# A change to a kernel

A Trainium2 kernel in raw Bass. Each change is traced through the code before it is run; then its result is given, and at the end why.

## The inputs

From the reference program:

~~~python
kernel_name = 'mk_gps_d2_gnn_r8_f0ffe3'
~~~

The reference program's inputs, by name, type and shape:

~~~text
x: float32 [3125, 512]
src: int32 [53125]
dst: int32 [53125]
edge_attr_32: float32 [53125, 32]
edge_attr_4: float32 [53125, 4]
L0_gnn_Wk: float32 [512, 512]
L0_gnn_bk: float32 [512]
L0_gnn_Wq: float32 [512, 512]
L0_gnn_bq: float32 [512]
L0_gnn_Wv: float32 [512, 512]
L0_gnn_bv: float32 [512]
L0_gnn_Wff: float32 [512, 512]
L0_gnn_bff: float32 [512]
L0_mix_qkv_w: float32 [1536, 512]
L0_mix_qkv_b: float32 [1536]
L0_mix_out_w: float32 [512, 512]
L0_mix_out_b: float32 [512]
L0_mix_ln_gamma: float32 [512]
L0_mix_ln_beta: float32 [512]
L0_ffn_Wg: float32 [512, 8]
L0_ffn_bg: float32 [8]
L0_ffn_W1: float32 [8, 512, 256]
L0_ffn_b1: float32 [8, 256]
L0_ffn_W2: float32 [8, 256, 512]
L0_ffn_b2: float32 [8, 512]
L1_gnn_W_pre0: float32 [128, 128]
L1_gnn_b_pre0: float32 [128]
L1_gnn_W_pre1: float32 [128, 128]
L1_gnn_W_nd0: float32 [128, 128]
L1_gnn_b_nd0: float32 [128]
L1_gnn_W_nd1: float32 [128, 128]
L1_gnn_W_g1: float32 [256, 256]
L1_gnn_b_g1: float32 [256]
L1_gnn_W_g2: float32 [256, 256]
L1_gnn_b_g2: float32 [256]
L1_gnn_W_f1: float32 [32, 32]
L1_gnn_W_f2: float32 [32, 512]
L1_gnn_W_s1: float32 [384, 32]
L1_gnn_W_s2: float32 [32, 512]
L1_gnn_W_o0: float32 [128, 128]
L1_gnn_b_o0: float32 [128]
L1_gnn_W_o1: float32 [128, 128]
L1_mix_W_qkv: float32 [1536, 512]
L1_mix_W_proj: float32 [512, 512]
L1_mix_b_proj: float32 [512]
L1_ffn_Wg: float32 [512, 16]
L1_ffn_bg: float32 [16]
L1_ffn_We: float32 [16, 512, 512]
L1_ffn_be: float32 [16, 512]
~~~

## The kernel

This version passes the check below. Parts that the changes do not touch are left out, as marked.

~~~python
from contextlib import ExitStack
import concourse.bass as bass
from concourse import mybir
F32 = mybir.dt.float32
I32 = mybir.dt.int32
I16 = mybir.dt.int16
BF16 = mybir.dt.bfloat16
F16 = mybir.dt.float16
ALU = mybir.AluOpType
ACT = mybir.ActivationFunctionType
AX = mybir.AxisListType.X
RMAX = bass.bass_isa.ReduceOp.max
P = 128
N = 3125
D = 512
NT = -(-N // P)
# ... lines 17 to 19 left out
ET = -(-E // (P * EU)) * EU
EB = ET // EU
EH = EU // 2
U = 5
NB = NT // U
H = 8
# ... lines 26 to 33 left out
NX0 = 8
# ... lines 35 to 57 left out
def need(eng, sem, value):
    if isinstance(value, int) and value <= 0:
        return
    eng.wait_ge(sem, value)
# ... lines 62 to 74 left out
class Stage:
# ... lines 76 to 85 left out
    def sb(self, name, shape, dt=F32):
        return self.ctx.enter_context(self.nc.sbuf_tensor(f"{self.name}_{name}", shape, dt))
    def ps(self, name, shape, dt=F32):
        return self.ctx.enter_context(self.nc.psum_tensor(f"{self.name}_{name}", shape, dt))
# ... lines 90 to 92 left out
class Steps:
    def __init__(self, eng, sem, per_pass):
        self.eng, self.sem, self.per_pass, self.base, self.k = eng, sem, per_pass, 0, 0
    def begin(self, i):
        self.base, self.k = i * self.per_pass, 0
    def did(self, ins):
        self.k += 1
        ins.then_inc(self.sem, 1)
    def wait(self):
        self.eng.wait_ge(self.sem, self.base + self.k)
    def end(self):
        assert self.k == self.per_pass, (self.k, self.per_pass)
def norm_factors(vec, s_step, at, keep, tmp, eps=1e-5):
# ... lines 106 to 132 left out
def sort_keys(vec, s_k, s_key, s_cnt, s_member, sort, keep):
# ... lines 134 to 143 left out
    def first_members():
        mine = slice(0, U)
# ... lines 146 to 148 left out
    def rank(g):
# ... lines 150 to 172 left out
    def place(c):
# ... lines 174 to 204 left out
def front0(nc, io, keep):
    with Stage(nc, "f0") as s:
# ... lines 207 to 212 left out
        xn, xh, xnT, xhT = s.sb("xn", [P, 2, D]), s.sb("xh", [P, 2, D]), s.sb("xnT", [P, 3, D]), s.sb("xhT", [P, 2, D])
# ... lines 214 to 219 left out
        sort.mine, tmp = s.sb("mine", [P, 1]), s.sb("tmp", [P, 2, U])
# ... lines 221 to 226 left out
        s_xn, s_xh, s_tp, s_xT, s_xhT, s_mm, s_rows = (s.sem(n) for n in (
# ... lines 228 to 240 left out
        s_mix, s_y, s_e, s_el, s_v, s_kv, s_q, s_end = (s.sem(n) for n in (
# ... lines 242 to 248 left out
        with nc.Block() as block:
            @block.sync
            def _(sp):
# ... lines 252 to 277 left out
                def tables(i):
                    for j in range(U):
# ... lines 280 to 287 left out
                        for w in range(3):
                            sp.wait_ge(s_rows, 3 * n + w + 1)
                            out, mine = (io["q_rows"], io["kv_rows"], io["kv_rows"])[w][P * n:P * (n + 1), 0:D], rows[:, w, 0:D]
                            if w == 2:
                                out = io["kv_rows"][P * n:P * (n + 1), D:D + ACCW].rearrange("p (k c) -> p k c", k=2)
                                mine = rows[:, 2, :].rearrange("p (k c) -> p k c", k=2)
# ... lines 294 to 339 left out
            def _(vec):
# ... lines 341 to 345 left out
                keys, first_members, rank, totals, bases, place, placed, reached, owners = sort_keys(vec, s_k, s_key, s_cnt0, s_member, sort, keep)
# ... lines 347 to 372 left out
                def norms(n):
# ... lines 374 to 379 left out
                    if n >= SHARED:
                        vec.wait_ge(s_xn, n + 1)
                        vec.wait_ge(s_res, n)
                        vec.tensor_tensor(keep.X[:, n, :], keep.X[:, n, :], xn[:, n % 2, :], ALU.add).then_inc(s_res, 1)
# ... lines 384 to 427 left out
                def tables(i):
                    for j in range(U):
# ... lines 430 to 432 left out
                        for w in range(3):
# ... lines 434 to 439 left out
                            mine, add = rows[:, w, 0:D], (acc[w][:], bias[:, w, :])
                            if w == 2:
                                mine = rows[:, 2, :].rearrange("p (k c) -> p k c", k=2)[:, :, 0:D // 2]
                                add = (x.rearrange("p (k c) -> p k c", k=2) for x in add)
                            vec.tensor_tensor(mine, *add, ALU.add).then_inc(s_rows, 1)
                written_out(NB, tables)
                vec.wait_ge(s_b, 48)
                def mix_sums(b):
# ... lines 448 to 450 left out
                    vec.tensor_tensor(y[:, 0, :].rearrange("p (c n) -> p c n", c=KC),
                                      acc[0][:].rearrange("p (c n) -> p c n", c=KC),
                                      bq[:].unsqueeze(2).broadcast_to([P, KC, P]), ALU.add).then_inc(s_y, 1)
                    vec.wait_ge(s_mix, 3 * b + 2)
                    vec.tensor_tensor(y[:, 1, :], acc[1][:], bkv[:, 0, :], ALU.add).then_inc(s_y, 1)
                def mix_values(b):
                    vec.wait_ge(s_mix, 3 * b + 3)
                    vec.tensor_tensor(v[:, :, 0:P], acc[2][:].rearrange("p (c n) -> p c n", c=KC),
                                      bkv[:, 1, :].rearrange("p (c n) -> p c n", c=KC), ALU.add).then_inc(s_v, 1)
                def mix_elu(b, last):
                    vec.wait_ge(s_e, 4 * b + 2)
                    vec.scalar_tensor_tensor(y[:, 0, :], y[:, 0, :], 0.0, e[:, 0, :], ALU.max, ALU.add).then_inc(s_el, 1)
                    vec.wait_ge(s_e, 4 * b + 4)
# ... lines 464 to 491 left out
            def _(act):
# ... lines 493 to 496 left out
                def twice_normed(n):
                    act.wait_ge(s_xn, n + 1)
                    act.wait_ge(s_v1, NORM * (n // U + 1))
                    need(act, s_tp, 2 * (n - 1))
                    act.activation(xh[:, n % 2, :], xn[:, n % 2, :], ACT.Copy, scale=keep.rstd2[:, n:n + 1]).then_inc(s_xh, 1)
                def members(a):
# ... lines 503 to 507 left out
                    mine = sort.member[:, U * a:U * (a + 1)]
                    act.activation(mine, mine, ACT.Relu, scale=-1.0, bias=1.0).then_inc(s_member, 1)
# ... lines 510 to 515 left out
                def tables(i):
                    for j in range(U):
                        n = U * i + j
                        act.wait_ge(s_tp, 2 * n + 1)
# ... lines 520 to 523 left out
                        act.wait_ge(s_tp, 2 * n + 2)
# ... lines 525 to 540 left out
                def mix(b):
                    for k in range(2):
                        act.wait_ge(s_y, 2 * b + k + 1)
                        need(act, s_el, 2 * (b - 1) + k + 1)
                        act.activation(e[:, k, :], y[:, k, :], ACT.Relu, scale=-1.0).then_inc(s_e, 1)
                        act.wait_ge(s_e, 4 * b + 2 * k + 1)
                        act.activation(e[:, k, :], e[:, k, :], ACT.Exp, scale=-1.0).then_inc(s_e, 1)
# ... lines 548 to 557 left out
            def _(pe):
# ... lines 559 to 561 left out
                def transposes(n):
                    pe.wait_ge(s_xn, n + 1)
# ... lines 564 to 567 left out
                    ins.then_inc(s_tp, 1)
# ... lines 569 to 573 left out
                    ins.then_inc(s_tp, 1)
# ... lines 575 to 628 left out
                def sums(b, last):
                    pe.wait_ge(s_v, b + 1)
# ... lines 631 to 663 left out
def attend0(nc, io, keep):
    with Stage(nc, "s0") as s:
        R, NL, T, VH = 14, 4, 3, H // 2
# ... lines 667 to 684 left out
        s_g = [s.sem(f"gathered{k}") for k in range(R)]
# ... lines 686 to 703 left out
        with nc.Block() as block:
# ... lines 705 to 733 left out
            def _(pool):
                def gather(t):
# ... lines 736 to 739 left out
                    ).then_inc(s_g[t % R], 16)
                def message(t):
                    pool.wait_ge(s_exp, t // 4 + 1)
                    pool.wait_ge(s_g[t % R], 16 * (t // R + 1))
                    rows = half(t, 0)[:, 0:D // 2].rearrange("p (h d) -> p h d", h=VH)
                    pool.tensor_tensor(rows, rows, weights(t, 0).unsqueeze(2).broadcast_to([P, VH, DH]), ALU.mult).then_inc(s_first, 1)
# ... lines 746 to 753 left out
            def _(vec):
                vec.memset(ones1[:], 1.0).then_inc(s_const, 1)
                vec.tensor_scalar(nident, keep.ident[:], -DH ** -0.5, None, ALU.mult).then_inc(s_const, 1)
# ... lines 757 to 760 left out
                def product(t):
                    vec.wait_ge(s_g[t % R], 16 * (t // R + 1))
                    vec.wait_ge(s_mm, t + 1)
                    vec.tensor_tensor(kv[:, t % R, 0:D], pq[t % 2][:], kv[:, t % R, 0:D], ALU.mult).then_inc(s_prod, 1)
                def score(t):
                    vec.wait_ge(s_prod, t + 1)
                    need(vec, s_exp, t // 4 - 3)
                    vec.tensor_reduce(scores(t), by_head(kv[:, t % R, 0:D]), AX, ALU.add).then_inc(s_att, 1)
                def mask(g):
                    vec.wait_ge(s_att, 4 * (g + 1))
                    scores = att[:, g % 4, 0:4 * H].rearrange("p (a h) -> p a h", a=4)
                    vec.tensor_tensor(scores, scores, empty[:, 4 * g:4 * g + 4].unsqueeze(2).broadcast_to([P, 4, H]), ALU.add).then_inc(s_mask, 1)
                def lane_maxima(g):
                    vec.wait_ge(s_mask, g + 1)
                    vec.reduce_max(att[:, (g + 1) % 4, 4 * H:4 * H + 1], att[:, g % 4, :], AX).then_inc(s_col, 1)
                def lowest(g):
                    vec.wait_ge(s_max, g + 1)
                    vec.tensor_reduce(low[:, g % 4:g % 4 + 1], pz[:, 0:P], AX, ALU.min).then_inc(s_low, 1)
# ... lines 779 to 781 left out
                def add(t, node):
# ... lines 783 to 785 left out
                    mine = keep.acc[:, node, :].rearrange("p (k c) -> p k c", k=2)
# ... lines 787 to 819 left out
            def _(act):
# ... lines 821 to 840 left out
                def exps(g):
                    act.wait_ge(s_shift, g + 1)
                    for t in range(4 * g, 4 * g + 4):
                        act.wait_ge(s_g[t % R], 16 * (t // R + 1))
                    first, wrap = 4 * g % R, min(4, R - 4 * g % R)
                    for a, b, at in ((0, wrap, first), (wrap, 4, 0)):
                        if a < b:
                            out = kv[:, at:at + b - a, D:D + ACCW].rearrange("p t (k c) -> p t k c", k=2)[:, :, :, D // 2:HW]
                            mine = att[:, g % 4, H * a:H * b].rearrange("p (t k h) -> p t k h", k=2, h=VH)
                            ins = act.activation(out, mine, ACT.Exp, bias=shift[:, g % 4:g % 4 + 1], scale=DH ** -0.5)
                    ins.then_inc(s_exp, 1)
                    if g > 0:
                        need(act, s_add, 4 * (g - 4) + 1)
                        act.activation(fade[:, g % 4:g % 4 + 1], low[:, (g - 1) % 4:(g - 1) % 4 + 1], ACT.Exp,
                                       bias=low[:, g % 4:g % 4 + 1], scale=-1.0).then_inc(s_fade, 1)
                def message(t):
                    act.wait_ge(s_exp, t // 4 + 1)
                    act.wait_ge(s_g[t % R], 16 * (t // R + 1))
# ... lines 859 to 862 left out
                def soften(i, k):
# ... lines 864 to 870 left out
                    elif k == 2:
                        act.wait_ge(s_soft, 3 * i + 1)
                        act.activation(soft, soft, ACT.Exp, scale=-1.0).then_inc(s_soft, 1)
# ... lines 874 to 897 left out
            def _(pe):
# ... lines 899 to 926 left out
                def sums(t):
# ... lines 928 to 932 left out
                    mine = same[:, t // 4 % T, t % 4, :]
# ... lines 934 to 963 left out
        ins = pe.transpose(bank[:, P * c:P * (c + 1)], kv[:, c, 0:P], ident[:])
# ... lines 965 to 968 left out
        ins = pe.matmul(bank[:, cols], ksum[:, c, :], q[:, cols], start=True, stop=True)
# ... lines 970 to 974 left out
def merge0(nc, io, keep):
    with Stage(nc, "g0") as s:
# ... lines 977 to 988 left out
        with nc.Block() as block:
            @block.sync
            def _(sp):
                def x_back(n):
                    sp.wait_ge(s_agg, n + 1)
                    sp.dma_start(keep.X[:, n, :], io["x1"][P * n:P * (n + 1), :]).then_inc(s_back[n % U], 16)
# ... lines 995 to 1002 left out
            def _(pool):
# ... lines 1004 to 1008 left out
                for n in range(NT):
                    pool.wait_ge(s_back[n % U], 16 * (n // U + 1))
                    pool.tensor_tensor(keep.X[:, n, :], keep.X[:, n, :], extra[:, 0, :], ALU.add).then_inc(s_res, 1)
            @block.vector
            def _(vec):
                st = Steps(vec, s_st, 2)
                def norm_edges(i, j):
                    n = U * i + j
                    st.begin(n)
                    sums = keep.acc[:, n, :].rearrange("p (k c) -> p k c", k=2)
                    den = sums[:, :, D // 2:HW]
                    st.did(vec.scalar_tensor_tensor(z[:, 0, :].rearrange("p (k h) -> p k h", k=2), den, 0.0, den, ALU.is_equal, ALU.add))
                    st.wait()
                    st.did(vec.reciprocal(z[:, 1, :], z[:, 0, :]))
# ... lines 1023 to 1027 left out
                def divide_queries(i, j):
                    n = U * i + j
                    vec.wait_ge(s_zq, n + 1)
                    vec.reciprocal(zq[:, n % 2, :], zq[:, n % 2, :]).then_inc(s_rq, 1)
                    vec.wait_ge(s_rq, n + 1)
                    vec.tensor_tensor(q[:, j, :], q[:, j, :], zq[:, n % 2, :], ALU.mult).then_inc(s_q, 1)
                def add(i, j):
# ... lines 1035 to 1037 left out
                    vec.tensor_tensor(keep.X[:, n, :], keep.X[:, n, :], pout[n % 2][:], ALU.add).then_inc(s_x, 1)
                    vec.wait_ge(s_x, n + 1)
                    vec.bn_stats(keep.stats[:, n, :], keep.X[:, n, :])
# ... lines 1041 to 1081 left out
            def _(pe):
# ... lines 1083 to 1087 left out
                def turn(i, j):
# ... lines 1089 to 1091 left out
                    for c in range(KC):
                        cols = slice(P * c, P * (c + 1))
                        ins = pe.transpose(tpa[n % 2][:, cols], a[:, j, cols], keep.ident[:])
                    ins.then_inc(s_ta, 1)
                turn_kv(pe, keep.kv, keep.ident, pk[1]).then_inc(s_kv, 1)
# ... lines 1097 to 1121 left out
def norm_rows(nc, io, keep, name):
    with Stage(nc, name) as s:
        tmp = s.sb("tmp", [P, 2, NT])
        s_v, s_r = s.sem("steps"), s.sem("roots")
        with nc.Block() as block:
            @block.vector
            def _(vec):
                at = norm_factors(vec, s_v, 0, keep, tmp)
                vec.wait_ge(s_r, 1)
                vec.reciprocal(keep.rstd[:], keep.rstd[:]).then_inc(s_v, 1)
                vec.wait_ge(s_v, at + 1)
            @block.scalar
            def _(act):
                act.wait_ge(s_v, STATS)
                act.activation(keep.rstd[:], keep.rstd[:], ACT.Sqrt).then_inc(s_r, 1)
def gates0(nc, io, keep):
    with Stage(nc, "r0") as s:
        RING = 2 * U
        GW = U * P // 2
        xn = s.sb("xn", [P, RING, D])
        wg, bg, lower8 = s.sb("wg", [P, KC, NX0]), s.sb("bg", [NX0, 1]), s.sb("lower8", [P, NX0 * NX0])
        upper, ones, zero = s.sb("upper", [P, P]), s.sb("ones", [P, P]), s.sb("zero", [P, 1])
        numbers, tokens = s.sb("numbers", [P, P]), s.sb("tokens", [P, NT])
        lgT = s.sb("lgT", [NX0, NP])
        g = s.sb("g", [P, NT, NX0])
        m = s.sb("m", [P, NT])
        place, pick, part = s.sb("place", [P, NT, NX0]), s.sb("pick", [P, 2, NT, NX0]), s.sb("part", [P, 2, NT, NX0])
        chosen, count = s.sb("chosen", [P, NX0, NT]), s.sb("count", [P, NX0, NT])
        upto, total, base, size, start = (s.sb(n, [P, w]) for n, w in (
            ("upto", NX0 + 1), ("total", NX0), ("base", NX0), ("size", NX0), ("start", NX0)))
        padded, rows = s.sb("padded", [P, NX0], I32), s.sb("rows", [P, 2, NT], I32)
        pos, row, tile = (s.sb(n, [P, 2, NT]) for n in ("pos", "row", "tile"))
        reached, owner = s.sb("reached", [1, XO, NX0]), s.sb("owner", [1, XO])
        with ExitStack() as early:
            xT = early.enter_context(nc.sbuf_tensor("r0_xT", [P, 2, KC, U * P], F32))
        rank, eq = s.sb("rank", [P, NT, NX0 * NX0]), s.sb("eq", [P, NT, NX0 * NX0])
        here, mine = s.sb("here", [P, RING, P]), s.sb("mine", [P, RING, XS])
        tp = [s.ps(f"tp{k}", [P, D]) for k in range(U)]
        pl = s.ps("pl", [NX0, D])
        pg = s.ps("pg", [P, NT * NX0])
        pc = s.ps("pc", [P, D])
        s_w, s_up, s_xn, s_tp, s_xT, s_l, s_lT, s_g, s_e, s_v = (s.sem(n) for n in (
            "weights", "constants", "normed", "transposed", "xT", "logits", "logitsT", "turned", "exps", "steps"))
# ... lines 1165 to 1170 stand in the diff
                sp.dma_start(wg[:], io["wg0"].rearrange("(c p) n -> p c n", p=P)).then_inc(s_w, 16)
                sp.dma_start(bg[:], io["bg0"][:, :]).then_inc(s_w, 16)
                sp.dma_start(lower8[:], io["lower8"][:, :]).then_inc(s_w, 16)
                sp.dma_start(upper[:], io["upper"][:, :]).then_inc(s_up, 16)
                sp.dma_start(numbers[:], io["numbers"][:, :]).then_inc(s_up, 16)
                sp.dma_start(tokens[:], io["tokens"][:, :]).then_inc(s_up, 16)
                for n in range(NT):
                    sp.wait_ge(s_xn, n + 1)
                    sp.dma_start(io["xn"][P * n:P * (n + 1), :], xn[:, n % RING, :]).then_inc(s_row[n % RING], 16)
                for e in range(NX0):
                    sp.dma_start(keep.w1[:, e], io["w1"][e].rearrange("(c p) n -> p c n", p=P)).then_inc(s_x, 16)
                for e in range(NX0):
                    sp.dma_start(keep.w2[:, e], io["w2"][e].rearrange("(c p) n -> p c n", p=P)).then_inc(s_x, 16)
                sp.dma_start(keep.b1[:].rearrange("p e n -> p (e n)"), io["b1"][0].partition_broadcast(P)).then_inc(s_x, 16)
                sp.dma_start(keep.b2[:].rearrange("p e n -> p (e n)"), io["b2"][0].partition_broadcast(P)).then_inc(s_x, 16)
                for k in range(RING):
                    sp.wait_ge(s_row[k], 16 * len(range(k, NT, RING)))
                sp.wait_ge(s_x, 16 * (2 * NX0 + 2))
            @block.vector
# ... lines 1190 to 1230 stand in the diff
                for k in range(2):
                    at.did(vec.tensor_scalar(pick[:, k], place[:], float(k), None, ALU.is_equal))
                at.wait()
                flat = "p e t -> p (e t)"
                at.did(vec.tensor_tensor_scan(count[:].rearrange(flat), chosen[:].rearrange(flat),
                                              zero[:].broadcast_to([P, NX0 * NT]), 0.0, ALU.add, ALU.add))
                at.did(vec.memset(upto[:, 0:1], 0.0))
                at.wait()
                at.did(vec.tensor_copy(upto[:, 1:NX0 + 1], count[:, :, NT - 1]))
                at.wait()
                vec.tensor_tensor(total[:], upto[:, 1:NX0 + 1], upto[:, 0:NX0], ALU.subtract).then_inc(s_total, 1)
                vec.wait_ge(s_cnt, 1)
                at.did(vec.tensor_scalar(padded[:], pc[:, NX0:2 * NX0], P - 1.0, None, ALU.add))
                at.did(vec.tensor_tensor(base[:], pc[:, 0:NX0], upto[:, 0:NX0], ALU.subtract))
                at.wait()
                at.did(vec.tensor_scalar(padded[:], padded[:], -P, None, ALU.bitwise_and))
                at.wait()
                at.did(vec.tensor_copy(size[:], padded[:]))
                at.wait()
                at.did(vec.tensor_tensor_scan(start[:], size[:], zero[:].broadcast_to([P, NX0]), 0.0, ALU.add, ALU.add))
                at.wait()
                at.did(vec.tensor_tensor(start[:], start[:], size[:], ALU.subtract))
# ... lines 1253 to 1255 left out
                at.did(vec.tensor_tensor(count[:], count[:], base[:].unsqueeze(2).broadcast_to([P, NX0, NT]), ALU.add))
                at.wait()
                by_token = count[:].rearrange("p e t -> p t e")
                for k in range(2):
                    at.did(vec.tensor_tensor(part[:, k], pick[:, k], by_token, ALU.mult))
                at.wait()
                at.did(vec.tensor_reduce(pos[:], part[:], AX, ALU.add))
# ... lines 1263 to 1269 left out
                at.did(vec.tensor_tensor(tile[:], pos[:], row[:], ALU.subtract))
# ... lines 1271 to 1274 left out
                for n in range(NT):
                    for k in range(2):
                        q = 2 * n + k
                        need(vec, s_in, q - RING + 1)
                        vec.tensor_scalar(here[:, q % RING, :], numbers[:], row[:, k, n:n + 1], None, ALU.is_equal)
                        vec.tensor_scalar(mine[:, q % RING, :], numbers[:, 0:XS], tile[:, k, n:n + 1], tokens[:, n:n + 1],
                                          ALU.is_equal, ALU.mult).then_inc(s_hot, 1)
                at.did(vec.tensor_tensor(part[:], pick[:], g[:].unsqueeze(1).broadcast_to([P, 2, NT, NX0]), ALU.mult))
                at.did(vec.tensor_scalar(start[:], start[:], 1.0 / P, None, ALU.mult))
                at.wait()
                vec.tensor_reduce(keep.gates[:], part[:], AX, ALU.add)
                span = [1, XO, NX0]
                at.did(vec.tensor_tensor(reached[:], numbers[0:1, 0:XO].unsqueeze(2).broadcast_to(span),
                                         start[0:1].unsqueeze(1).broadcast_to(span), ALU.is_ge))
                at.wait()
                at.did(vec.tensor_reduce(owner[:], reached[:], AX, ALU.add))
                at.wait()
                at.did(vec.tensor_scalar(keep.expert_of[:], owner[:], -1.0, None, ALU.add))
                vec.wait_ge(s_in, 2 * NT)
                at.did(vec.tensor_copy(keep.token_of[:], pc[:, 2 * NX0:2 * NX0 + XS]))
# ... lines 1295 to 1301 stand in the diff
                        need(act, s_l, 2 * (i - 1))
                        act.activation(xT[:, i % 2, :, P * j:P * (j + 1)], tp[j][:].rearrange("p (c n) -> p c n", c=KC),
                                       ACT.Copy).then_inc(s_xT, 1)
                    for h in range(2):
# ... lines 1306 to 1316 stand in the diff
                        pe.wait_ge(s_xn, n + 1)
                        need(pe, s_xT, n - U + 1)
                        for c in range(KC):
                            cols = slice(P * c, P * (c + 1))
                            ins = pe.transpose(tp[j][:, cols], xn[:, n % RING, cols], keep.ident[:])
                        ins.then_inc(s_tp, 1)
                    pe.wait_ge(s_xT, U * (i + 1))
                    for h in range(2):
                        q = 2 * i + h
                        need(pe, s_lT, q)
                        for c in range(KC):
# ... lines 1328 to 1337 stand in the diff
                pe.matmul(pc[:, 0:NX0], upper[:], total[:], start=True, stop=True)
                pe.matmul(pc[:, NX0:2 * NX0], ones[:], total[:], start=True, stop=True).then_inc(s_cnt, 1)
                for q in range(2 * NT):
                    pe.wait_ge(s_hot, q + 1)
                    pe.matmul(pc[:, 2 * NX0:2 * NX0 + XS], here[:, q % RING, :], mine[:, q % RING, :],
                              start=q == 0, stop=q == 2 * NT - 1).then_inc(s_in, 1)
def expert_regs(nc, engine, keep, n):
    _, four = nc.values_load_multi_w_load_instructions(
        keep.expert_of[0:1, n:n + 4], engines=[engine], min_val=0, max_val=NX0 - 1,
        skip_runtime_bounds_check_because="each owner counts the starts of 8 experts that a tile has reached, less one, and the first starts at 0")
    return four
def experts0(nc, io, keep):
    with Stage(nc, "e0") as s:
        FC = QF // P
        RX, RY = 6, 4
        xrow, xT = s.sb("xrow", [P, RX, D]), s.sb("xT", [P, 2, D])
        pre, hid, hT = (s.sb(n, [P, 2, QF]) for n in ("pre", "hid", "hT"))
        y = s.sb("y", [P, RY, D])
        tp, py = ([s.ps(f"{n}{k}", [P, D]) for k in range(2)] for n in ("tp", "py"))
        ph, tg = ([s.ps(f"{n}{k}", [P, D]) for k in range(2)] for n in ("ph", "tg"))
        zero = s.sb("zero", [P, 2 * D])
        count, lower, spare = s.sb("count", [P, ET]), s.sb("lower", [P, P]), s.sb("spare", [P, 1])
# ... lines 1360 to 1365 left out
        s_tp, s_xT, s_h, s_pre, s_hid, s_tg, s_hT, s_mm, s_y = (s.sem(n) for n in (
            "transposed", "xT", "hidden", "biased", "gelus", "gelusT", "hT", "products", "rows"))
        with nc.Block() as block:
# ... lines 1369 to 1386 left out
            def _(pool):
                pool.memset(zero[:], 0.0).then_inc(s_zero, 1)
                sources = io["src_lines"]
                def lines(b):
                    need(pool, s_cnt, EH * (b - 1))
                    mine = sources[EH * P * b:EH * P * (b + 1)].partition_broadcast(P)
                    pool.dma_start(line[:, b % 2].rearrange("p t n -> p (t n)"), mine).then_inc(s_line[b % 2], 16)
                for n in range(XS):
# ... lines 1395 to 1398 left out
                    need(pool, s_tp, n - RX + 1)
                    pool.indirect_dma_start(
                        xrow[:, n % RX, :], None, io["xn"],
# ... lines 1402 to 1404 left out
            def _(vec):
# ... lines 1406 to 1416 left out
                def counts(b, h):
                    vec.wait_ge(s_line[b % 2], 16 * (b // 2 + 1))
                    for a in range(4):
                        t = EH * b + 4 * h + a
                        need(vec, s_cnt, t - 1)
                        vec.scalar_tensor_tensor(junk[:, a % 2], line[:, b % 2, 4 * h + a, :], keep.src[:, t:t + 1], lower[:],
                                                 ALU.is_equal, ALU.mult, accum_out=count[:, t:t + 1]).then_inc(s_cnt, 1)
                vec.wait_ge(s_low, 32)
                for n in range(XS + 2):
# ... lines 1426 to 1433 left out
                    if n == 2 * EB:
                        vec.wait_ge(s_cnt, ET)
                        lead_rows(vec, s_lead, keep.src, count, spare, go, leads)
            @block.scalar
            def _(act):
                def turned(n):
                    act.wait_ge(s_tp, n + 1)
# ... lines 1441 to 1459 left out
            def _(pe):
                expert = []
                def turn(n):
                    pe.wait_ge(s_x[n % RX], 16 * (n // RX + 1))
                    need(pe, s_xT, n - 1)
                    for c in range(KC):
                        cols = slice(P * c, P * (c + 1))
                        ins = pe.transpose(tp[n % 2][:, cols], xrow[:, n % RX, cols], keep.ident[:])
                    ins.then_inc(s_tp, 1)
# ... lines 1469 to 1477 left out
                def turn_hidden(n):
                    pe.wait_ge(s_hid, n + 1)
                    need(pe, s_hT, n - 1)
                    for f in range(FC):
                        cols = slice(P * f, P * (f + 1))
# ... lines 1483 to 1501 left out
def tables1(nc, io, keep):
    with Stage(nc, "t1") as s:
# ... lines 1504 to 1508 left out
        xn = s.sb("xn", [P, U, D])
# ... lines 1510 to 1516 left out
        pg = [s.ps(f"pg{k}", [P, D]) for k in range(4)]
        s_w, s_wab = s.sem("weights"), s.sem("folded")
        s_xn, s_res, s_tp, s_xT, s_p0, s_p0T, s_pr, s_drow = (s.sem(n) for n in (
            "normed", "residual", "transposed", "xT", "scalars", "scalarsT", "projections", "destination_rows"))
        s_sq, s_sum, s_n1, s_g1, s_g1T, s_g2, s_g2T, s_x1, s_nd, s_row = (s.sem(n) for n in (
# ... lines 1522 to 1527 left out
        s_a0, s_a1, s_stats, s_v, s_r = (s.sem(n) for n in (
# ... lines 1529 to 1532 left out
        with nc.Block() as block:
            @block.sync
            def _(sp):
# ... lines 1536 to 1543 left out
                def body(i):
# ... lines 1545 to 1550 left out
                    sp.wait_ge(s_row, U * (i + 1))
# ... lines 1552 to 1571 left out
            def _(vec):
# ... lines 1573 to 1582 left out
                def back_rows(i):
                    for j in range(U + 2):
# ... lines 1585 to 1589 left out
                        if j >= 2:
                            vec.wait_ge(s_a1, n - 1)
                            vec.bn_stats(keep.stats[:, n - 2, :], keep.X[:, n - 2, :]).then_inc(s_stats, 1)
                    vec.wait_ge(s_stats, U * (i + 1))
                    norm_factors(vec, s_v, NORM * i, factors(i), tmp)
                def inverse_roots(i):
                    nodes = slice(U * i, U * (i + 1))
                    vec.wait_ge(s_r, i + 1)
                    vec.reciprocal(keep.rstd[:, nodes], keep.rstd[:, nodes]).then_inc(s_v, 1)
                    vec.wait_ge(s_v, NORM * i + STATS + 1)
                    vec.tensor_scalar(resid[:, 0, nodes], keep.rstd[:, nodes], 1.0, None, ALU.add).then_inc(s_v, 1)
                    vec.scalar_tensor_tensor(resid[:, 1, nodes], keep.mean[:, nodes], -1.0, keep.rstd[:, nodes],
                                             ALU.mult, ALU.mult).then_inc(s_v, 1)
                def normed(i):
                    for j in range(U):
                        n = U * i + j
                        need(vec, s_tp, n - U + 1)
                        vec.tensor_scalar(xn[:, j, :], keep.X[:, n, :], keep.mean[:, n:n + 1], keep.rstd[:, n:n + 1],
                                          ALU.subtract, ALU.mult).then_inc(s_xn, 1)
# ... lines 1609 to 1613 left out
                def node_row(i, j):
# ... lines 1615 to 1618 left out
                    vec.tensor_copy(srow[:, j, P:D], pr[j % 2][:, P:D]).then_inc(s_row, 1)
                back_rows(0)
                inverse_roots(0)
                vec.wait_ge(s_v, NORM)
# ... lines 1623 to 1628 left out
                def body(i):
                    if i + 1 < NB:
                        vec.wait_ge(s_v, NORM * (i + 2))
# ... lines 1632 to 1647 left out
            def _(act):
# ... lines 1649 to 1652 left out
                def roots(i):
                    act.wait_ge(s_v, NORM * i + STATS)
                    act.activation(keep.rstd[:, U * i:U * (i + 1)], keep.rstd[:, U * i:U * (i + 1)], ACT.Sqrt).then_inc(s_r, 1)
                def turned(i):
                    need(act, s_xout, 16 * U * (i - 1))
                    need(act, s_x1, i - 1)
                    for j in range(U):
                        act.wait_ge(s_tp, U * i + j + 1)
# ... lines 1661 to 1669 left out
                def residuals(i):
                    act.wait_ge(s_v, NORM * (i + 1))
                    for j in range(U):
                        n = U * i + j
                        act.wait_ge(s_xn, n + 1)
# ... lines 1675 to 1712 left out
            def _(pe):
                def turns(i):
                    for j in range(U):
                        n = U * i + j
                        pe.wait_ge(s_xn, n + 1)
# ... lines 1718 to 1721 left out
                        ins.then_inc(s_tp, 1)
# ... lines 1723 to 1727 left out
                def hidden(i):
                    need(pe, s_g2T, 4 * i)
                    for k in range(4):
# ... lines 1731 to 1735 left out
                        pe.matmul(pg[k][:, 0:HW], w_g1[:, 1, P * f:P * (f + 1)], n1[:, half], start=False, stop=True).then_inc(s_g1, 1)
# ... lines 1737 to 1746 left out
                def gates(i):
                    pe.wait_ge(s_g1T, 4 * (i + 1))
                    for k in range(4):
# ... lines 1750 to 1752 left out
                        pe.matmul(pg[k][:, 0:HW], w_g2[:, 1, P * f:P * (f + 1)], g1[:, 1, half], start=False, stop=True).then_inc(s_g2, 1)
                def sources(i):
                    pe.wait_ge(s_x1, i + 1)
                    pe.wait_ge(s_drow, U * (i + 1))
                    for j in range(U):
                        n = U * i + j
                        if j >= 2:
                            pe.wait_ge(s_row, n - 1)
# ... lines 1761 to 1776 left out
def edges1(nc, io, keep):
    with Stage(nc, "m1") as s:
        S, R, B = 12, 4, 4
        SD = EH
        GATHER, PAIR = 10, 8
        BW = B * P
# ... lines 1783 to 1809 left out
        s_g = [s.sem(f"gathered{k}") for k in range(S)]
        s_add = [s.sem(f"added{k}") for k in range(R)]
        s_prod, s_ip, s_ipT, s_h, s_soft, s_hid, s_wm, s_wf, s_w2, s_xs, s_st, s_away, s_same, s_msg, s_seg, s_row = (s.sem(n) for n in (
# ... lines 1813 to 1834 left out
        with nc.Block() as block:
            @block.sync
            def _(sp):
                def line_in(g):
                    need(sp, s_same, g - G + 1)
                    mine = io["src_lines"][BW * g:BW * (g + 1)].partition_broadcast(P)
                    sp.dma_start(line[:, g % G].rearrange("p t n -> p (t n)"), mine).then_inc(s_line[g % G], 16)
# ... lines 1842 to 1855 left out
                for g in range(groups + G):
# ... lines 1857 to 1860 left out
                    h, part = g // ahead - 1, g % ahead
# ... lines 1862 to 1874 left out
            def _(pool):
                def gather(b, k):
# ... lines 1877 to 1879 left out
                    for n, row, table in ((0, drow[:, k % SD, :], io["drow"]), (1, srow[:, (EU * b + k) % S, :], io["srow"])):
# ... lines 1881 to 1883 left out
                        ).then_inc(s_g[t % S], 16)
                def scatter(b, k):
                    t = EU * b + k
                    pool.wait_ge(s_row, t + 1)
# ... lines 1888 to 1911 left out
            def _(vec):
# ... lines 1913 to 1922 left out
                def pair(b, k):
                    vec.wait_ge(s_g[(EU * b + k) % S], 32 * ((EU * b + k) // S + 1))
# ... lines 1925 to 1959 left out
                def mixer(b, k):
# ... lines 1961 to 1981 left out
                    if n is not None and j == 4:
                        vec.wait_ge(s_zq, n + 1)
                        need(vec, s_ps, n)
                        vec.reciprocal(z, px[0:H, 0:P]).then_inc(s_rq, 1)
# ... lines 1986 to 1991 left out
                def by_heads():
# ... lines 1993 to 1995 left out
                    for c in range(KC):
                        mine = kvs[:, c, 0:P].rearrange("p (h d) -> p h d", h=2)
# ... lines 1998 to 2006 left out
                def kv_sums(n, part):
                    chunks, width = (slice(0, 3), 3) if part == 0 else (slice(3, KC), 1)
                    vec.wait_ge(s_px, PX * n + 3 + part)
                    vec.wait_ge(s_kvs, 2 * n + part + 1)
# ... lines 2011 to 2030 left out
            def _(act):
# ... lines 2032 to 2041 left out
                def scaled(b, k):
                    t, par = EU * b + k, k % 2
                    act.wait_ge(s_g[(EU * b + k) % S], 32 * ((EU * b + k) // S + 1))
# ... lines 2045 to 2061 left out
                def soften(b, k):
# ... lines 2063 to 2067 left out
                    act.activation(soft[:], soft[:], ACT.Exp, scale=-1.0).then_inc(s_soft, 1)
# ... lines 2069 to 2082 left out
                def rows(b, k):
# ... lines 2084 to 2086 left out
                    act.activation(out[:, k % R, :], pm[:], ACT.Copy).then_inc(s_row, 1)
# ... lines 2088 to 2357 left out
def route1(nc, io, keep):
    with Stage(nc, "r1") as s:
        xn, xT = s.sb("xn", [P, U, D]), s.sb("xT", [P, U, D])
        sums = s.sb("sums", [P, NT, KC])
        wg, bg, order = s.sb("wg", [P, KC, NX1]), s.sb("bg", [P, NX1]), s.sb("order", [P, NX1])
        mean, l, m, pick = s.sb("mean", [P, KC]), s.sb("l", [P, NX1]), s.sb("m", [P, 4]), s.sb("pick", [P, 2, NX1])
        tp = [s.ps(f"tp{k}", [P, D]) for k in range(2)]
        pl = s.ps("pl", [P, NX1])
        s_w, s_f, s_xn, s_tp, s_xT, s_sum, s_mean, s_l, s_st, s_e = (s.sem(n) for n in (
# ... lines 2367 to 2514 left out
def program(nc, io, stop=99):
    with Stage(nc, "keep") as s:
        keep = Kept()
        keep.acc = s.sb("x", [P, NT, ACCW])
        keep.X = keep.acc[:, :, 0:D]
        keep.ident = s.sb("ident", [P, P])
        keep.stats = s.sb("stats", [P, NT, 6])
        keep.mean, keep.rstd, keep.rstd2 = (s.sb(n, [P, NT]) for n in ("mean", "rstd", "rstd2"))
        keep.valid = s.sb("valid", [P, NT])
        keep.src = s.sb("src", [P, ET])
# ... lines 2525 to 2529 left out
        with Stage(nc, "keep0") as s0:
# ... lines 2531 to 2533 left out
            with ExitStack() as early:
                keep.sort.rec = early.enter_context(nc.sbuf_tensor("sort_rec", [P, ET, 2], I32))
                keep.sort.key, keep.sort.idx, keep.sort.hi, keep.sort.lane = (
                    early.enter_context(nc.sbuf_tensor(f"sort_{n}", [P, ET], I32)) for n in ("key", "idx", "hi", "lane"))
                keep.sort.group, keep.sort.pos = (early.enter_context(nc.sbuf_tensor(f"sort_{n}", [P, ET], F32)) for n in ("group", "pos"))
            keep.free = s0.sb("free", [P, ST * H])
            with Stage(nc, "queries") as s1:
                with ExitStack() as early:
                    keep.sort.member, keep.sort.rank = (early.enter_context(nc.sbuf_tensor(f"sort_{n}", [P, NT, ET], F16)) for n in ("member", "rank"))
                    keep.sort.work = early.enter_context(nc.sbuf_tensor("sort_work", [P, NT, SORT_W], F32))
                    keep.sort.tiles, keep.sort.reached = (early.enter_context(nc.sbuf_tensor(f"sort_{n}", [NT, ST], F32)) for n in ("tiles", "reached"))
# ... lines 2545 to 2564 left out
            keep.gate, keep.expert = s4.sb("gate", [P, 1]), s4.sb("expert", [P, 1], I32)
# ... lines 2566 to 2678 left out
~~~

## The check

Each version is built for the chip and then run in the instruction-level simulator with its race detector on. The run must end, and the outputs must be finite and agree with the reference within bounds. A version can fail by a data race, a semaphore race, a deadlock, NaN or inf, wrong values, a read of memory that it has not written, or a refusal by the build. The simulator fills memory that was never written with NaN and refuses most reads of bytes that still belong to an earlier tile.

## Change 1, to the kernel above

~~~diff
--- before.py
+++ after.py
@@ -1165,6 +1165,7 @@
         s_const, s_p, s_total, s_cnt, s_hot, s_in, s_x = (s.sem(n) for n in (
             "ones", "place_steps", "expert_totals", "expert_counts", "one_hots", "tokens_put", "expert_weights"))
         s_row = [s.sem(f"row_out{k}") for k in range(RING)]
+        CHAIN = 10
         with nc.Block() as block:
             @block.sync
             def _(sp):
@@ -1190,41 +1191,49 @@
             def _(vec):
                 vec.memset(ones[:], 1.0).then_inc(s_const, 1)
                 vec.memset(zero[:], 0.0)
-                for n in range(NT):
-                    k = n % RING
-                    need(vec, s_tp, n - RING + 1)
-                    need(vec, s_row[k], 16 * (n // RING))
-                    vec.tensor_scalar(xn[:, k, :], keep.X[:, n, :], keep.mean[:, n:n + 1], keep.rstd[:, n:n + 1],
-                                      ALU.subtract, ALU.mult).then_inc(s_xn, 1)
-                st = Steps(vec, s_v, 0)
-                st.begin(0)
-                def over(x):
-                    return x.unsqueeze(2).broadcast_to([P, NT, NX0])
+                st = Steps(vec, s_v, CHAIN)
+                def normed(i):
+                    for n in range(U * i, U * (i + 1)):
+                        k = n % RING
+                        need(vec, s_tp, n - RING + 1)
+                        need(vec, s_row[k], 16 * (n // RING))
+                        vec.tensor_scalar(xn[:, k, :], keep.X[:, n, :], keep.mean[:, n:n + 1], keep.rstd[:, n:n + 1],
+                                          ALU.subtract, ALU.mult).then_inc(s_xn, 1)
+                def places(i):
+                    mine = slice(U * i, U * (i + 1))
+                    top, gate, wide = m[:, mine], g[:, mine], [P, U, NX0, NX0]
+                    st.begin(i)
+                    vec.wait_ge(s_g, i + 1)
+                    logits = pg[:, NX0 * U * i:NX0 * U * (i + 1)].rearrange("p (t e) -> p t e", e=NX0)
+                    st.did(vec.tensor_reduce(top, logits, AX, ALU.max))
+                    st.wait()
+                    st.did(vec.tensor_tensor(gate, logits, top.unsqueeze(2).broadcast_to([P, U, NX0]), ALU.subtract))
+                    vec.wait_ge(s_e, i + 1)
+                    st.did(vec.tensor_reduce(top, gate, AX, ALU.add))
+                    st.wait()
+                    st.did(vec.reciprocal(top, top))
+                    st.wait()
+                    st.did(vec.tensor_tensor(gate, gate, top.unsqueeze(2).broadcast_to([P, U, NX0]), ALU.mult))
+                    st.wait()
+                    r4, e4 = (x[:, mine].rearrange("p t (a b) -> p t a b", b=NX0) for x in (rank, eq))
+                    this, other = gate.unsqueeze(3).broadcast_to(wide), gate.unsqueeze(2).broadcast_to(wide)
+                    st.did(vec.tensor_tensor(r4, other, this, ALU.is_gt))
+                    st.did(vec.tensor_tensor(e4, other, this, ALU.is_equal))
+                    st.wait()
+                    st.did(vec.tensor_tensor(eq[:, mine], eq[:, mine], lower8[:].unsqueeze(1).broadcast_to([P, U, NX0 * NX0]), ALU.mult))
+                    st.wait()
+                    st.did(vec.tensor_tensor(rank[:, mine], rank[:, mine], eq[:, mine], ALU.add))
+                    st.wait()
+                    st.did(vec.tensor_reduce(place[:, mine], r4, AX, ALU.add))
+                    st.end()
+                normed(0)
+                normed(1)
                 vec.wait_ge(s_w, 48)
-                vec.wait_ge(s_g, 1)
-                logits = pg[:].rearrange("p (t e) -> p t e", e=NX0)
-                st.did(vec.tensor_reduce(m[:], logits, AX, ALU.max))
-                st.wait()
-                st.did(vec.tensor_tensor(g[:], logits, over(m[:]), ALU.subtract))
-                vec.wait_ge(s_e, 1)
-                st.did(vec.tensor_reduce(m[:], g[:], AX, ALU.add))
-                st.wait()
-                st.did(vec.reciprocal(m[:], m[:]))
-                st.wait()
-                st.did(vec.tensor_tensor(g[:], g[:], over(m[:]), ALU.mult))
-                st.wait()
-                wide = [P, NT, NX0, NX0]
-                r4, e4 = (x[:].rearrange("p t (a b) -> p t a b", b=NX0) for x in (rank, eq))
-                this, other = g[:].unsqueeze(3).broadcast_to(wide), g[:].unsqueeze(2).broadcast_to(wide)
-                st.did(vec.tensor_tensor(r4, other, this, ALU.is_gt))
-                st.did(vec.tensor_tensor(e4, other, this, ALU.is_equal))
-                st.wait()
-                st.did(vec.tensor_tensor(eq[:], eq[:], lower8[:].unsqueeze(1).broadcast_to([P, NT, NX0 * NX0]), ALU.mult))
-                st.wait()
-                st.did(vec.tensor_tensor(rank[:], rank[:], eq[:], ALU.add))
-                st.wait()
-                st.did(vec.tensor_reduce(place[:], r4, AX, ALU.add))
-                st.wait()
+                for i in range(NB):
+                    if i + 2 < NB:
+                        normed(i + 2)
+                    places(i)
+                vec.wait_ge(s_v, CHAIN * NB)
                 at = Steps(vec, s_p, 0)
                 at.begin(0)
                 at.did(vec.tensor_scalar(chosen[:], place[:].rearrange("p t e -> p e t"), 2.0, None, ALU.is_lt))
@@ -1295,7 +1304,12 @@
                 at.wait()
             @block.scalar
             def _(act):
+                act.preload_act_table_set("natural_log_exp_and_others")
                 act.wait_ge(s_w, 48)
+                def exps(i):
+                    mine = g[:, U * i:U * (i + 1)]
+                    act.wait_ge(s_v, CHAIN * i + 2)
+                    act.activation(mine, mine, ACT.Exp).then_inc(s_e, 1)
                 for i in range(NB):
                     for j in range(U):
                         act.wait_ge(s_tp, U * i + j + 1)
@@ -1306,11 +1320,17 @@
                         q = 2 * i + h
                         act.wait_ge(s_l, q + 1)
                         act.activation(lgT[:, q * GW:(q + 1) * GW], pl[:, 0:GW], ACT.Identity, bias=bg[:]).then_inc(s_lT, 1)
-                act.wait_ge(s_v, 2)
-                act.activation(g[:], g[:], ACT.Exp).then_inc(s_e, 1)
+                    if i > 0:
+                        exps(i - 1)
+                exps(NB - 1)
             @block.tensor
             def _(pe):
                 pe.wait_ge(s_w, 48)
+                def turned_back(i):
+                    pe.wait_ge(s_lT, 2 * (i + 1))
+                    for n in range(U * i, U * (i + 1)):
+                        ins = pe.transpose(pg[:, NX0 * n:NX0 * (n + 1)], lgT[:, P * n:P * (n + 1)], keep.ident[0:NX0, 0:NX0])
+                    ins.then_inc(s_g, 1)
                 for i in range(NB):
                     for j in range(U):
                         n = U * i + j
@@ -1328,10 +1348,9 @@
                             ins = pe.matmul(pl[:, 0:GW], wg[:, c, :], xT[:, i % 2, c, GW * h:GW * (h + 1)],
                                             start=c == 0, stop=c == KC - 1)
                         ins.then_inc(s_l, 1)
-                pe.wait_ge(s_lT, 2 * NB)
-                for n in range(NT):
-                    ins = pe.transpose(pg[:, NX0 * n:NX0 * (n + 1)], lgT[:, P * n:P * (n + 1)], keep.ident[0:NX0, 0:NX0])
-                ins.then_inc(s_g, 1)
+                    if i > 0:
+                        turned_back(i - 1)
+                turned_back(NB - 1)
                 pe.wait_ge(s_const, 1)
                 pe.wait_ge(s_up, 48)
                 pe.wait_ge(s_total, 1)
~~~

### Trace

1. The diff, in order.
 - `CHAIN = 10`: step constant for `s_v`.
 - Vector: the `xn` loop becomes `normed(i)`. The single softmax/rank chain over all of `m`, `g`, `rank`, `eq`, `place` becomes `places(i)` over five nodes, reading a slice of `pg`. Loop: `normed(0)`, `normed(1)`, then `normed(i + 2)`, `places(i)`. Touches `s_tp`, `s_row`, `s_xn`, `s_g`, `s_e`, `s_v`.
 - Scalar: table preload; `exps(i - 1)` after each block `i`, and `exps(NB - 1)` last. Touches `g`, `s_v`, `s_e`.
 - Tensor: `turned_back(i)` transposes five nodes of `lgT` into `pg`, after block `i + 1`. Touches `s_lT`, `s_g`.

2. Does `CHAIN = 10` agree with the increments? NT = 25, U = 5, NB = 5. `places` calls `did` for max, subtract, sum, reciprocal, multiply, is_gt, is_equal, eq multiply, rank add, place reduce: 10. `st.end()` asserts the same. `exps(i)` waits for 10i + 2, the subtract. For i = 0, 2, 4 that is 2, 22, 42. The final wait is 50. Counts agree.

3. Dependencies inside `places`. The max is waited on before the subtract. The subtract has no `st.wait()`, but `vec.wait_ge(s_e, i + 1)` follows, and `exps(i)` has waited for the subtract's own increment, so both `gate` and the old `top` are settled before the sum writes `top`. Sum, reciprocal and multiply are each waited on. is_gt and is_equal write different tensors and are waited on together. The eq multiply, the rank add and the place reduce each follow a wait. `lower8` was loaded under `vec.wait_ge(s_w, 48)`, three DMAs of 16. Closed.

4. Can the new loops deadlock? Vector issues `normed(0..1)` freely: `n - RING + 1` is at most 0 with RING = 10. `normed(2)` needs `s_tp` up to 5, from tensor block 0. `places(0)` needs `s_g` 1, which follows tensor block 1 and needs only `normed(1)` and scalar block 1. Scalar then waits in `exps(0)` for `s_v` 2, which `places(0)` gives before it waits for `s_e` 1. Middle trip: `places(2)` needs `s_g` 3, after tensor block 3, whose `xn` comes from `normed(3)` issued at i = 1. Last: `places(4)` needs `turned_back(4)`, which needs only `s_lT` 10. No cycle.

5. `pg` is [P, 200] fp32, 800 bytes, so all slices share one bank. Is each `turned_back` ordered after the preceding `places` has read it? `turned_back(1)` stands after tensor block 2, which has `pe.wait_ge(s_xT, 15)`. Scalar makes those `s_xT` increments after `exps(0)`, hence after `s_v` 2, when both reads of `pg` are done. The same holds for `turned_back(2)` and `turned_back(3)`.
 The last one differs: `turned_back(3)` is followed at once by `turned_back(4)`, whose wait is `s_lT` 10. Scalar raises that in block 4, before `exps(3)`. `turned_back(3)` lets `places(3)` read columns 120:160 while the tensor engine may write 160:200 of the same bank on the same partitions. The Trainium skill's PSUM page says two engines on one bank and quadrant at once is a collision even at disjoint columns. Nothing printed orders these two. This is a first finding.

6. Who owns the bytes of `rank` and `eq` when `places(0)` writes them? The declarations are unchanged:
 `with ExitStack() as early:` / `xT = early.enter_context(nc.sbuf_tensor("r0_xT", [P, 2, KC, U * P], F32))` / and, outside the `with`, `rank, eq = s.sb("rank", [P, NT, NX0 * NX0]), s.sb("eq", [P, NT, NX0 * NX0])`.
 Leaving the context frees `xT` in the allocator although the instructions still use it, so `rank`, `eq` and what follows are laid over it. Sizes per partition: KC = D / P = 4, so `xT` is 2 × 4 × 640 × 4 = 20480 bytes, with parity 0 at 0:10240 and parity 1 at 10240:20480. `rank` is 25 × 64 × 4 = 6400 bytes, at 0:6400; `eq` at 6400:12800. `here` and `mine` come after, and are written only in the later one-hot loop.

7. Was the overlay safe before? The removed chain waited `vec.wait_ge(s_g, 1)`, where `s_g` came once, after the tensor engine waited `s_lT` for `2 * NB`. Scalar's last logits implied the last matmul reading `xT`. So all uses of `xT` were over. That single wait protected the overlay and the diff takes it apart.

8. The new order, first trip. `places(0)` passes `s_g` 1 once `turned_back(0)` ends, after tensor block 1. After `s_e` 1 vector writes `rank[:, 0:5]`, bytes 0:1280, and `eq[:, 0:5]`, bytes 6400:7680. Those lie in `xT` parity 0. Block 2 uses parity 0: scalar's `act.activation(xT[:, i % 2, :, P * j:P * (j + 1)], ...)` with i = 2, j = 0, c = 0 writes bytes 0:512; j = 1 writes 512:1024. Chunk c = 2 spans 5120:7680, so `eq` hits its columns 320:640.

9. Does any wait separate them? Scalar issues `exps(0)` and then block 2's copies; these wait on `s_tp` 11 onward and `need(act, s_l, 2)`. Neither depends on the `did` of is_gt. Vector's is_gt depends on `s_e` 1 and its own steps, not on `s_xT` or `s_l` of block 2. The tensor engine's block 2 matmuls read parity 0 after `s_xT` 15, also without a wait on `s_v`. Two engines write the same bytes, and a third reads them, unordered. Every schedule has this lack of order.

10. Middle and last trips. `places(2)` writes `rank` at 2560:3840 and `eq` at 8960:10240, both parity 0, while block 4 fills and reads parity 0. `places(3)` writes `eq` at 10240:11520, parity 1, last used by block 3, whose matmuls precede `turned_back(3)`; that piece is ordered. In the other direction, block 4's copies can overwrite `rank[:, 0:5]` before its add or place reduce reads it, so values may also be corrupted.

11. Remaining places. The preload names the set that the skill says holds exp and ln; Copy and Identity are described there as filler in every set. `lgT` slices are read behind `s_lT` `2 * (i + 1)`. The transposes write disjoint columns with nothing accumulating in `pg`. Both `exps` and `places` slices are legal SBUF/PSUM operands. No fault here.

12. Ranking: the unordered writes of `rank`/`eq` over live `xT` bytes are met first, at `places(0)` against block 2, and are present on every schedule. The `pg` bank overlap at `turned_back(4)` is later and of the same class. Wrong values would be a consequence that the race detector should precede. The forecast is a data race.

Verdict before the run: it fails with a data race (chance of passing: 4 in 100).

### Result

The version failed with a data race.

~~~text
RaceCondition: Single-core race (core 0)
WRITE(r0_rank) without proper synchronization with prior op WRITE(r0_xT) which is Activation instruction #3253, but this WRITE is only synchronized with Activation instructions through #3252.
Prior Instruction I-32004 : ACT Activation wait:S[r0_logits]>=2 out=[dt.float32@r0_xT_set:[[5120, 128], [640, 4], [1, 128]]] in=[dt.float32@r0_tp0_set:[[512, 128], [1, 512]], 0, 1, 0] func=ActivationFunctionType.Copy  update:S[r0_xT]++1
Current Instruction I-31659 : DVE TensorTensor wait:S[r0_steps]>=5 out=[dt.float32@r0_rank_set:[[1600, 128], [1, 320]]] in=[dt.float32@r0_g_set:[[200, 128], [8, 5], [0, 8], [1, 8]], dt.float32@r0_g_set:[[200, 128], [1, 40], [0, 8]]] op=AluOpType.is_gt  update:S[r0_steps]++1
~~~

## Why change 1 failed

Another version passed the same check. Against the failing version:

~~~diff
--- before.py
+++ after.py
@@ -1145,17 +1145,18 @@
         lgT = s.sb("lgT", [NX0, NP])
         g = s.sb("g", [P, NT, NX0])
         m = s.sb("m", [P, NT])
-        place, pick, part = s.sb("place", [P, NT, NX0]), s.sb("pick", [P, 2, NT, NX0]), s.sb("part", [P, 2, NT, NX0])
-        chosen, count = s.sb("chosen", [P, NX0, NT]), s.sb("count", [P, NX0, NT])
+        place = s.sb("place", [P, NT, NX0])
         upto, total, base, size, start = (s.sb(n, [P, w]) for n, w in (
             ("upto", NX0 + 1), ("total", NX0), ("base", NX0), ("size", NX0), ("start", NX0)))
         padded, rows = s.sb("padded", [P, NX0], I32), s.sb("rows", [P, 2, NT], I32)
         pos, row, tile = (s.sb(n, [P, 2, NT]) for n in ("pos", "row", "tile"))
         reached, owner = s.sb("reached", [1, XO, NX0]), s.sb("owner", [1, XO])
+        rank, eq = s.sb("rank", [P, U, NX0 * NX0]), s.sb("eq", [P, U, NX0 * NX0])
         with ExitStack() as early:
             xT = early.enter_context(nc.sbuf_tensor("r0_xT", [P, 2, KC, U * P], F32))
-        rank, eq = s.sb("rank", [P, NT, NX0 * NX0]), s.sb("eq", [P, NT, NX0 * NX0])
         here, mine = s.sb("here", [P, RING, P]), s.sb("mine", [P, RING, XS])
+        pick, part = s.sb("pick", [P, 2, NT, NX0]), s.sb("part", [P, 2, NT, NX0])
+        chosen, count = s.sb("chosen", [P, NX0, NT]), s.sb("count", [P, NX0, NT])
         tp = [s.ps(f"tp{k}", [P, D]) for k in range(U)]
         pl = s.ps("pl", [NX0, D])
         pg = s.ps("pg", [P, NT * NX0])
@@ -1215,14 +1216,14 @@
                     st.wait()
                     st.did(vec.tensor_tensor(gate, gate, top.unsqueeze(2).broadcast_to([P, U, NX0]), ALU.mult))
                     st.wait()
-                    r4, e4 = (x[:, mine].rearrange("p t (a b) -> p t a b", b=NX0) for x in (rank, eq))
+                    r4, e4 = (x[:].rearrange("p t (a b) -> p t a b", b=NX0) for x in (rank, eq))
                     this, other = gate.unsqueeze(3).broadcast_to(wide), gate.unsqueeze(2).broadcast_to(wide)
                     st.did(vec.tensor_tensor(r4, other, this, ALU.is_gt))
                     st.did(vec.tensor_tensor(e4, other, this, ALU.is_equal))
                     st.wait()
-                    st.did(vec.tensor_tensor(eq[:, mine], eq[:, mine], lower8[:].unsqueeze(1).broadcast_to([P, U, NX0 * NX0]), ALU.mult))
+                    st.did(vec.tensor_tensor(eq[:], eq[:], lower8[:].unsqueeze(1).broadcast_to([P, U, NX0 * NX0]), ALU.mult))
                     st.wait()
-                    st.did(vec.tensor_tensor(rank[:, mine], rank[:, mine], eq[:, mine], ALU.add))
+                    st.did(vec.tensor_tensor(rank[:], rank[:], eq[:], ALU.add))
                     st.wait()
                     st.did(vec.tensor_reduce(place[:, mine], r4, AX, ALU.add))
                     st.end()
@@ -1328,6 +1329,8 @@
                 pe.wait_ge(s_w, 48)
                 def turned_back(i):
                     pe.wait_ge(s_lT, 2 * (i + 1))
+                    if i > 0:
+                        pe.wait_ge(s_v, CHAIN * (i - 1) + 2)
                     for n in range(U * i, U * (i + 1)):
                         ins = pe.transpose(pg[:, NX0 * n:NX0 * (n + 1)], lgT[:, P * n:P * (n + 1)], keep.ident[0:NX0, 0:NX0])
                     ins.then_inc(s_g, 1)
~~~

The cause is the overlay. `xT` is allocated inside `with ExitStack() as early:`, and `rank, eq` are allocated after that context closes, so they take its bytes: `rank` 0:6400 and `eq` 6400:12800 of 20480 per partition. The earlier passing kernel held its whole chain behind `vec.wait_ge(s_g, 1)`, raised once after `pe.wait_ge(s_lT, 2 * NB)`, when every use of `xT` was over. The change raises `s_g` after tensor block 1.

`places(0)` then writes `rank` bytes 0:1280 by `is_gt` at steps 5. The message's prior write waits `r0_logits` >= 2 and reads `tp0`, which is block 2, j = 0, parity 0, bytes 0:512 of chunk 0. The last scalar instruction ordered before `is_gt` is `exps(0)`, just before that copy. The deciding rule is in the message: the write must be synchronized with the prior write to the same bytes.

The repair cures it: `rank, eq` shrink to U nodes and are allocated before `xT`, and `places` uses them whole. `pick`, `part`, `chosen` and `count` take the overlay and are written only after `vec.wait_ge(s_v, CHAIN * NB)`.

No chip run is shown, but wrong values are possible there: the Trainium skill's overview calls unsynced concurrent access to the same memory a real hazard, and here either the logits' input or the ranks can be overwritten.

The trace in hindsight. The forecast was right. Steps 8 and 9 decided it, naming the pair that the message prints.

Step 10 is false in "block 4's copies can overwrite `rank[:, 0:5]` before its add or place reduce reads it". Scalar reaches block 4 after `exps(1)` and `exps(2)`, which wait for `s_v` 12 and 22, while `places(0)` ends at 10. Block 2's copies are the ones that can do this.

The second fault, in step 5, `turned_back(4)` against the reads of `pg` in `places(3)`, holds by the code. The passing version lacks it: `pe.wait_ge(s_v, CHAIN * (i - 1) + 2)` waits for 32 at i = 4. The message does not settle it, since the run stopped earlier.

To carry over. When one late wait is split into per-block waits, list the tensors allocated after an `ExitStack` has released its bytes, and check that their first write still follows the last use of the released tensor. For a PSUM tensor within one bank, also check each new slice write against the other engine's reads.
